# A change to a kernel

A Trainium2 kernel in raw Bass. Each change is traced through the code before it is run; then its result is given, and at the end why.

## The inputs

From the reference program:

~~~python
kernel_name = 'mk_hybrid_d1_jaxref_r8_9f4598'
~~~

The reference program's inputs, by name, type and shape:

~~~text
L0_attn_a_x: float32 [8, 512, 128]
L0_attn_a_W_attn: float32 [128, 384]
L0_attn_a_b_attn: float32 [384]
L0_attn_a_W_proj: float32 [128, 128]
L0_attn_a_b_proj: float32 [128]
L0_attn_b_WQ: float32 [128, 128]
L0_attn_b_WK: float32 [128, 128]
L0_attn_b_WV: float32 [128, 128]
L0_ffn_expert_sel: float32 [64, 128]
L0_ffn_keys: float32 [64, 128, 128]
L0_ffn_values: float32 [64, 128, 128]
~~~

## The kernel

This version passes the check below. Parts that the changes do not touch are left out, as marked.

~~~python
from contextlib import ExitStack
from collections import deque
from itertools import count, zip_longest
import concourse.bass as bass
from concourse import mybir
F32 = mybir.dt.float32
BF16 = mybir.dt.bfloat16
I32 = mybir.dt.int32
U32 = mybir.dt.uint32
ALU = mybir.AluOpType
ACT = mybir.ActivationFunctionType
AX = mybir.AxisListType
ENG = mybir.EngineType
P = 128
B, T, C = 8, 512, 128
TT = T // P
NT = B * TT
NH, HD = 16, 8
NP = NH // 2
NE, TOPK = 64, 4
ROWS = B * T * TOPK
HALF = B // 2
PAGES = 128
assert PAGES * P >= ROWS // 2 + NE * (P - 1)
G = 4
U = 6
GROUPS = PAGES // G
# ... lines 28 to 33 left out
ROOT_STEPS = 3
EPS = 1e-5
SCALE_A = float(HD) ** -0.5
SCALE_B = float(C) ** -0.5
NEG = -1e30
JOBS = [
    (0, 1, "XT", 2), (0, 4, "Q", 2),
    (1, 0, "MROW1", 0), (1, 2, "K", 2), (1, 4, "RK", -2),
    (2, 1, "Y0", -1), (2, 3, "Y1", -1),
    (3, 0, "Y2", -1), (3, 2, "Y3", -1), (3, 4, "YT", -1),
    (4, 1, "PJ", -1), (4, 4, "TB", -2), (5, 0, "MROW0", 1),
# ... lines 45 to 61 stand in the diff
LAST_IT_B = B + 1
WIN = 192
OUTSIDE = T - WIN
# ... lines 65 to 68 left out
def steps_beside(it, place):
    out = []
    for part, table in BESIDE.items():
        before = sum(n for i in table for p, n in enumerate(table[i]) if (i, p) < (it, place))
        if it in table:
# ... lines 74 to 76 left out
    return 1 if (layer, half) in BESIDE else 2
def bank_numbers():
    n, out = [0] * 8, {}
    for it in range(-1, LAST_IT_B + 1):
        for bank, name, off in BJOBS:
# ... lines 82 to 101 left out
    for it in range(FIRST_IT, LAST_IT + 1):
        for k in range(8):
            yield it, k
def build(nc, x_d, w_d, bcol_d, wproj_d, bproj_d, trig_row_d, trig_col_d, wqkv_b_d, esel_d, keys_d, values_d, out_d):
    job = job_numbers()
    bjob = bank_numbers()
    with ExitStack() as ctx:
        def sb(name, shape, dt=F32):
            return ctx.enter_context(nc.sbuf_tensor(name, shape, dt))
        def sem(name):
            return ctx.enter_context(nc.semaphore(name))
# ... lines 113 to 131 left out
        vaug = sb("v_aug", [P, 2, TT, NH, 32])
# ... lines 133 to 137 left out
        bqk = sb("b_qk", [P, 2])
# ... lines 139 to 160 left out
        xnt = sb("xnt", [P, 2, T + 32])
        ropea = sb("rope_a", [P, 2, T])
# ... lines 163 to 170 left out
        mt = sb("max_t", [32, 2, T], BF16)
        yrc = sb("y_recip", [P, NH])
        ytwo = sb("y_tok_and_t", [P, 2, T])
        ytok = ytwo[:, 0, :].rearrange("p (t c) -> p t c", t=TT)
        yt2 = ytwo[:, 1, :]
# ... lines 176 to 178 left out
        ntt = sb("xn1_t", [P, T])
        sg = sb("sigmoid", [P, TT, NE])
# ... lines 181 to 185 left out
        msum = sb("chosen", [P, TT, NE], BF16)
# ... lines 187 to 218 left out
        qt, kt = (ropea[:, 0, :], ropea[:, 1, :]), (ropeb[:, 0, :], ropeb[:, 1, :])
# ... lines 220 to 225 left out
        pairs = sb("strip_pairs", [P, 15])
        four = sb("four_strips", [P, TT])
# ... lines 228 to 235 stand in the diff
        in_x_rest = sem("in_x_rest")
        in_w_later = sem("in_w_later")
# ... lines 238 to 245 stand in the diff
        ln1 = sem("ln1")
        rotated = sem("rotated")
# ... lines 248 to 256 left out
        s1_free = sem("s1_free")
# ... lines 258 to 304 left out
        NPOS = 16
# ... lines 306 to 311 stand in the diff
        def apart(layer, expert_step):
            table = BESIDE.get((layer, 1 - layer), {})
            for s in range(sum(sum(places) for places in table.values()), STEPS):
# ... lines 315 to 321 stand in the diff
                                  skip_runtime_bounds_check_because="the page table holds columns of experts")[1]
        block = ctx.enter_context(nc.Block())
        @block.sync
        def _(sp):
            sp.dma_start(x[:, 0:TT, :], x_d.rearrange("(t p) c -> p t c", p=P)[:, 0:TT, :]).then_inc(in_x, 16)
            for dst, src in ((w[:, :], w_d), (bcol[:, :], bcol_d), (trig_col[:, :], trig_col_d),
                             (yt2[:, 0:2 * C], trig_row_d.unsqueeze(0).broadcast_to([P, 2 * C]))):
                sp.dma_start(dst, src).then_inc(in_w, 16)
            for dst, src in ((wproj[:, :], wproj_d), (bproj[:, :], bproj_d.unsqueeze(0).broadcast_to([P, C])),
                             (wb[:, :], wqkv_b_d), (esel[:, :], esel_d)):
                sp.dma_start(dst, src).then_inc(in_w_later, 16)
            sp.dma_start(x[:, TT:, :], x_d.rearrange("(t p) c -> p t c", p=P)[:, TT:, :]).then_inc(in_x_rest, 16)
            sp.wait_ge(consts_v, NCONSTV)
# ... lines 335 to 340 left out
            def write_parts(b):
# ... lines 342 to 351 left out
                sp.wait_ge(act_split, 4 * b + 4)
                write(partm, (3, 5), (1, 5))
                sp.wait_ge(pool_split, 4 * b + 4)
                write(partl, (6,), (0,))
            def load_parts(g):
                b, hf, s = g // 2, g % 2, g % 4
                sp.wait_ge(parts_out, 192 * (b + 1))
                sp.wait_ge(rows_init, 160)
                if g >= 4:
                    sp.wait_ge(s2_ready, 20 * (g - 3))
                hs = slice(8 * hf, 8 * hf + 8)
                sp.dma_start(qs[:, s, :, :], qd[b % 2, hs].rearrange("(r h) q n -> (h q) r n", h=2)).then_inc(qk_landed[s], 16)
                sp.dma_start(kk[:, s, :, :], kd[b % 2, hs].rearrange("(r h) q n -> (h q) r n", h=2)).then_inc(qk_landed[s], 16)
# ... lines 365 to 371 stand in the diff
                    sp.dma_start(qs[64 * hb + 32:64 * hb + 36, s, :, :],
                                 md[s].rearrange("(r h q) n -> h q r n", h=2, q=4)[hb]).then_inc(mrow_landed[s], 16)
            def expert_weights(dst, src, lo, hi):
                sp.dma_start(dst[:, C * lo:C * hi].rearrange("p (e n) -> p e n", e=hi - lo),
                             src[lo:hi].rearrange("e p n -> p e n")).then_inc(ew_in, 16)
            def freed_weights(s):
                sp.wait_ge(s2_ready, 20 * (4 * B // 2 - 3 + s))
# ... lines 379 to 399 left out
            def expert_rows(layer, half):
# ... lines 401 to 404 left out
                for s in range(GROUPS + AHEAD):
# ... lines 406 to 411 left out
                    if s >= AHEAD:
                        n = group_number(layer, half, s - AHEAD)
                        sp.wait_ge(y_done, n + 1)
                        sp.dma_start(result_d[layer][half].rearrange("(n g p) c -> n p g c", g=G, p=P)[s - AHEAD],
# ... lines 416 to 419 left out
            for half in range(2 * B):
                if half % 2 or half >= 2 * B - 2:
                    lo = TT * (half // 2) if half < 2 * B - 2 else 2 * half
                    sp.wait_ge(combined, 16 * B + 8 * (half + 1))
                    sp.dma_start(out_d.rearrange("(t p) c -> p t c", p=P)[:, lo:2 * half + 2, :], x[:, lo:2 * half + 2, :]).then_inc(done_out, 16)
            sp.wait_ge(done_out, 16 * (B + 1))
# ... lines 426 to 434 stand in the diff
                if p == 0 and u == 0:
# ... lines 436 to 439 left out
                def block(hb, pair, j, at):
                    rows, n = slice(64 * hb, 64 * hb + 64), T - P * j
                    return pe.matmul(ps[:, v % 2, at:at + n], kk[rows, s, pair, P * j:P * j + P], qs[rows, s, pair, P * j:T],
# ... lines 443 to 446 left out
                else:
                    hb, blocks = KQ_UNITS[u]
                    for n, (j, at) in enumerate(blocks):
                        mm = block(hb, p, j, at)
                        if n == len(blocks) - 1:
                            mm.then_inc(s2_ready, 1)
                        yield mm
            def scores_qk(pr, u):
                g, p = pr // 4, pr % 4
                s = g % 4
# ... lines 457 to 465 stand in the diff
                                     start=first, stop=False)
# ... lines 467 to 472 left out
                else:
                    hb, blocks = QK_UNITS[u]
                    for order, (i, at) in enumerate(blocks):
                        yield block(hb, p, i, 0, P * (i + 1), at, order == 0)
# ... lines 477 to 479 left out
            def scores(kq, qk):
                for _ in zip_longest(kq, qk):
                    pass
            def values(grp, j):
# ... lines 484 to 490 stand in the diff
                        pe.wait_ge(rotated, 14)
                for q in range(4):
                    hb = q % 2
                    r, at = (hb, 2048 + 256 * (q // 2)) if j == 2 else (q // 2, 1024 * hb + {0: 0, 1: 512, 3: 896}[j])
                    mm = pe.matmul(ps[32 * q:32 * q + 32, 6, P * j:T],
                                   vaug[:, b % 2, j, 4 * (grp % 4) + q, :],
                                   prob[:, grp % 2, r, at:at + T - P * j], start=(j == 0), stop=(j == 3))
                if j == 3:
                    mm.then_inc(pv_done, 1)
            def logits(bank):
                for t in range(TT):
                    mm = pe.matmul(bank[:, NE * t:NE * t + NE], ntt[:, P * t:P * t + P], esel[:, :], start=True, stop=True)
                return mm
            def ranks(bank, layer, b):
                pe.wait_ge(msum_done, B * layer + b + 1)
                for t in range(TT):
                    o = bank[:, NE * t:NE * t + NE]
# ... lines 508 to 510 left out
                for t in range(TT):
                    mm = pe.matmul(bank[:, NE * TT:NE * TT + NE], onesb[:, :], msum[:, t, :], start=(t == 0), stop=(t == TT - 1))
                return mm
            def page_table(bank, layer, half):
                pe.wait_ge(own_seq, 5 * (2 * layer + half) + 5)
# ... lines 516 to 522 stand in the diff
                        mm = pe.transpose(miscb[:, P * i:P * i + P], mhigh[:, i, :], identb[:, :])
                elif name in ("XT", "NT", "YT"):
                    src = {"XT": xn0, "NT": xn1, "YT": ytok}[name]
                    if name != "YT":
                        pe.wait_ge(xn0_done if name == "XT" else xn1_done, TT * b + TT)
                    if name == "NT":
                        src = xn1[:, b % 2]
                    for t in range(TT):
                        mm = pe.transpose(misc[:, P * t:P * t + P], src[:, t, :], ident[:, :])
                elif name in ("Q", "K"):
                    pe.wait_ge(rotated, 12)
                    mm = pe.matmul(misc, wqk[:, "QK".index(name), :], xnt[:, b % 2, 0:T], start=True, stop=True)
                elif name == "V":
                    for t in range(TT):
                        mm = pe.matmul(misc[:, P * t:P * t + P], xnt[:, b % 2, P * t:P * t + P], w[:, 4 * C:], start=True, stop=True)
                elif name[0] == "Y":
                    i = int(name[1])
                    for n in range(4):
                        mm = pe.transpose(misc[:, P * n:P * n + P], yts[:, b % 2, n, P * i:P * i + P], ident[:, :])
                elif name == "PJ":
                    for t in range(TT):
                        mm = pe.matmul(misc[:, P * t:P * t + P], yt2[:, P * t:P * t + P], wproj[:, :], start=True, stop=True)
                elif name == "LG":
                    mm = logits(misc)
                elif name == "RK":
# ... lines 548 to 560 stand in the diff
                            pe.wait_ge(bank_free[i], max(n for k, n in bjob.values() if k == i) + 1)
                def bank_wait(done, n):
                    emptied = n if e_depth(layer, half) == 1 or n % GROUPS < 2 else n - 1
                    if emptied > 0 and n >= 2:
                        pe.wait_ge(done, emptied)
                if s < GROUPS:
# ... lines 567 to 569 left out
                    for i in range(G):
                        mm = pe.transpose(ps[:, e_bank(0, layer, half, n), P * i:P * i + P], xin[:, G * (n % U) + i, :], ident[:, :])
                    mm.then_inc(t1_ready, 1)
                if s >= 2:
                    cols = column_of(ENG.PE, half, G * (s - 2))
                if 1 <= s <= GROUPS:
# ... lines 576 to 580 left out
                    for i in range(G):
                        mm = pe.matmul(ps[:, e_bank(2, layer, half, n), P * i:P * i + P], ktile[:, v, P * i:P * i + P], xtt[:, v, P * i:P * i + P],
                                       start=True, stop=True)
                    mm.then_inc(h_ready, 1)
                if s >= 2:
# ... lines 586 to 589 left out
                    for i in range(G):
                        mm = pe.matmul(ps[:, e_bank(4, layer, half, n), P * i:P * i + P], hidt[:, v, P * i:P * i + P], vw[:, bass.ds(cols[i], C)],
# ... lines 592 to 613 left out
            def attention_b(name, b):
                bank, n = bjob[name, b]
                o = ps[:, bank, :]
                if n:
                    pe.wait_ge(bank_free[bank], n)
                elif bank < 6:
                    pe.wait_ge({1: t1_done, 3: h_done, 5: y_done}[bank], GROUPS * e_depth(0, 1))
# ... lines 621 to 627 stand in the diff
                        mm = pe.transpose(o[:, P * t:P * t + P], xn0[:, t, :], ident[:, :])
                elif name == "NT":
                    pe.wait_ge(ln3, 13 * b + 13)
                    for t in range(TT):
                        mm = pe.transpose(o[:, P * t:P * t + P], xn1[:, b % 2, t, :], ident[:, :])
                elif name == "Q":
                    pe.wait_ge(*evacuated("XT", b))
                    mm = pe.matmul(o, wb[:, 0:C], xnt[:, b % 2, 32:32 + T], start=True, stop=True)
                elif name == "K":
                    mm = pe.matmul(o, wb[:, C:2 * C], xnt[:, b % 2, 0:T], start=True, stop=True)
                elif name == "V":
                    for t in range(TT):
                        mm = pe.matmul(o[:, P * t:P * t + P], xnt[:, b % 2, P * t:P * t + P], wb[:, 2 * C:], start=True, stop=True)
                elif name == "VO":
                    pe.wait_ge(strip_seq, 5 * b + 5)
                    for t in range(TT):
                        at = P * ((t + 1) % TT)
                        mm = pe.matmul(o[64:65, at:at + P], outside[:, t:t + 1], wb[:, 2 * C:], start=True, stop=True)
                elif name == "LG":
                    pe.wait_ge(*evacuated("NT", b))
                    mm = logits(o)
                elif name == "RK":
                    mm = ranks(o, 1, b)
                elif name == "TB":
                    mm = page_table(o, 1, b // HALF)
                elif name[0] == "S":
                    pe.wait_ge(*evacuated("Q", b))
                    pe.wait_ge(*evacuated("K", b))
                    for t in (int(name[1]), int(name[2])):
                        at, n = WIN * (t % 2), min(WIN, T - P * t)
                        mm = pe.matmul(o[:, at:at + n], qt[b % 2][:, P * t:P * t + P], kt[b % 2][:, P * t:P * t + n],
# ... lines 659 to 686 left out
            for it in range(-1, LAST_IT_B + 1):
# ... lines 688 to 705 left out
                attend(it, "RK")
# ... lines 707 to 710 left out
                attend(it, "TB")
                beside(it, 13)
            apart(1, expert_step)
            for s in range(STEPS):
                expert_step(1, 1, s)
# ... lines 716 to 722 stand in the diff
                half, j = 2 * i // FILLS, i % (FILLS // 2)
                n = 2 * PAGES * P // FILLS
                act.dma_start(sorted_d[half][n * j:n * j + n, :].rearrange("(a p r) c -> p a (r c)", p=P, r=8),
                              zeros.unsqueeze(1).broadcast_to([P, n // (8 * P), 8 * C])).then_inc(filled[half], 16)
            def expert_step(layer, half, s):
# ... lines 728 to 740 left out
                if s >= 2:
# ... lines 742 to 745 left out
                    nc.scalar.copy(yout[:, G * (n % U):G * (n % U) + G, :],
                                   ps[:, e_bank(4, layer, half, n), :].rearrange("p (g n) -> p g n", g=G)).then_inc(y_done, 1)
            for it, k in slots():
                pr = 8 * it + k
                for u in range(5):
                    if 0 <= pr < B * NP:
# ... lines 752 to 755 left out
                        nc.scalar.activation(prob[:, grp % 2, pr % 2, PROB_AT[u]:PROB_AT[u] + T], ps[:, v % 2, :], ACT.Exp,
                                             scale=SCALE_A).then_inc(exp_done, 1)
                    if u == 4 and k % 2 and 0 <= pr - 3 < B * NP:
                        grp = (pr - 3) // 2
# ... lines 760 to 805 stand in the diff
                        for n in range(2):
                            nc.scalar.copy(parth[:, n, :], ropea[:, n, :]).then_inc(act_split, 1)
                    if (k, u) == (3, 2) and 0 <= it + 2 < B:
                        b = it + 2
                        for n in range(2):
                            act.wait_ge(pool_split, 4 * b + 1 + n)
                            nc.scalar.copy(partm[:, n, :], ropeb[:, n, :]).then_inc(act_split, 1)
# ... lines 813 to 824 stand in the diff
                    fill(4 * (it + 1) + k // 2)
            def bank_take(name, b):
                bank, n = bjob[name, b]
                act.wait_ge(bank_ready[bank], n + 1)
                return ps[:, bank, :], bank_free[bank]
            def attention_b(name, b):
                if name == "E":
                    act.wait_ge(nrow_done, b + 1)
                    nc.scalar.activation(probw[:, b % 2, :, WIN], nrow[:, b % 2, :], ACT.Exp)
# ... lines 834 to 840 left out
                o, free = bank_take(name, b)
# ... lines 842 to 853 left out
                elif name == "LG":
                    act.wait_ge(top_seq, 12 * (B + b - 1) + 9)
                    nc.scalar.activation(sg[:, :, :].rearrange("p t e -> p (t e)"), o[:, 0:TT * NE], ACT.Exp,
                                         scale=-1.0).then_inc(free, 1)
# ... lines 858 to 874 left out
            for it in range(-1, LAST_IT_B + 1):
# ... lines 876 to 887 left out
                attend(it, "Q")
                beside(it, 7)
                attend(it, "V")
# ... lines 891 to 897 left out
                expert_step(1, 1, s)
# ... lines 899 to 905 stand in the diff
                    if t % 2:
# ... lines 907 to 914 left out
                nc.vector.tensor_scalar(rs[:, :], mv[:, :, 1], EPS, None, ALU.add).then_inc(seq, 1)
# ... lines 916 to 924 left out
            def inverse_root(rs, b, seq, rstd):
                q = 3 * ROOT_STEPS * next(roots)
                dve.wait_ge(seq, 13 * b + 9)
                nc.vector.tensor_scalar(guess[:, :].bitcast(I32), rs[:, :].bitcast(I32), -0.5, ROOT_BITS,
                                        ALU.mult, ALU.add).then_inc(root_seq, 1)
                for i in range(ROOT_STEPS):
                    dve.wait_ge(root_seq, q + 3 * i + 1)
                    nc.vector.scalar_tensor_tensor(out=slope[:, :], in0=rs[:, :], scalar=-0.5, in1=guess[:, :],
                                                   op0=ALU.mult, op1=ALU.mult).then_inc(root_seq, 1)
                    dve.wait_ge(root_seq, q + 3 * i + 2)
                    nc.vector.tensor_tensor(slope[:, :], slope[:, :], guess[:, :], ALU.mult).then_inc(root_seq, 1)
                    dve.wait_ge(root_seq, q + 3 * i + 3)
                    last = i == ROOT_STEPS - 1
                    nc.vector.scalar_tensor_tensor(out=(rs if last else guess)[:, :], in0=slope[:, :], scalar=1.5, in1=guess[:, :],
                                                   op0=ALU.add, op1=ALU.mult).then_inc(rstd if last else root_seq, 1)
            def maxima(pr, u):
                p = pr % 4
# ... lines 942 to 948 stand in the diff
                    out, src = mx[:, 1, first:first + 3:2], bank.rearrange("p (h n) -> p h n", h=2)
# ... lines 950 to 954 left out
                nc.vector.tensor_reduce(out, src, AX.X, ALU.max).then_inc(s1_free, 1)
            def max_parts(g):
                q = 5 * g
                high = mhigh.rearrange("p t (h s) -> p t h s", s=4)
# ... lines 959 to 965 stand in the diff
                nc.vector.tensor_scalar(mcut[:, 1:, :, 0], mx[:, 1:, :], -1.0, None, ALU.mult).then_inc(mrow_seq, 1)
# ... lines 967 to 971 left out
            def rotate_weights():
                for n in range(2):
                    at = 6 * n
                    for m in range(2):
                        nc.vector.tensor_tensor(wrot[:, m, :], w[:, C * (2 * n + m):C * (2 * n + m + 1)], trig_row[:, m, :],
                                                ALU.mult).then_inc(rotated, 1)
                    dve.wait_ge(rotated, at + 2)
                    nc.vector.tensor_tensor(wqk[:, n, :], wrot[:, 0, :], wrot[:, 1, :], ALU.add).then_inc(rotated, 1)
                    for m in range(2):
                        nc.vector.tensor_tensor(brot[:, m:m + 1], bcol[:, 2 * n + m:2 * n + m + 1], trig_col[:, m:m + 1],
                                                ALU.mult).then_inc(rotated, 1)
                    dve.wait_ge(rotated, at + 5)
                    nc.vector.tensor_tensor(bqk[:, n:n + 1], brot[:, 0:1], brot[:, 1:2], ALU.add).then_inc(rotated, 1)
                    dve.wait_ge(rotated, at + 6)
                nc.vector.tensor_copy(bvrep, bcol[:, 4:5].broadcast_to([P, P])).then_inc(rotated, 1)
            def projected_bias():
                dve.wait_ge(in_w_later, 16 * 4)
# ... lines 989 to 1002 stand in the diff
                if b:
                    dve.wait_ge(top_seq, q)
                nc.vector.tensor_scalar(sg[:, :, :], sg[:, :, :], -1.0, -1.0, ALU.mult, ALU.add).then_inc(top_seq, 1)
                yield 0.4
                dve.wait_ge(top_seq, q + 1)
                for t in range(TT):
                    nc.vector.max(best[:, t, :], sg[:, t, :]).then_inc(top_seq, 1)
                    if t % 2:
                        yield 0.5
                for t in range(TT):
                    dve.wait_ge(top_seq, q + 2 + t)
                    nc.vector.max_index(idx8[:, t, :], best[:, t, :], sg[:, t, :]).then_inc(top_seq, 1)
                    if t % 2:
                        yield 0.6
                dve.wait_ge(top_seq, q + 9)
                nc.vector.tensor_copy(idxf[:, :, :], idx8[:, :, 0:TOPK]).then_inc(top_seq, 1)
                yield 0.7
                nc.vector.reciprocal(best[:, :, :], best[:, :, :]).then_inc(top_seq, 1)
                dve.wait_ge(top_seq, q + 11)
                nc.vector.tensor_scalar(top[:, TT * (b % B):TT * (b % B) + TT, :], best[:, :, :], -1.0, None, ALU.mult).then_inc(top_seq, 1)
                yield 0.8
                if b:
                    dve.wait_ge(prod_done, b)
                nc.vector.tensor_tensor(oh[:, :, :, :].rearrange("p t s e -> p (t s) e"),
                                        iota_e[:, :].unsqueeze(1).broadcast_to([P, TT * TOPK, NE]),
                                        idxf[:, :, :].rearrange("p t s -> p (t s)").unsqueeze(2).broadcast_to([P, TT * TOPK, NE]),
                                        ALU.is_equal).then_inc(oh_done, 1)
                yield 1.2
            def chosen(b, rank_sem, rank_n):
                dve.wait_ge(oh_done, b + 1)
                with nc.allow_low_precision(reason="0 and 1 are exact"):
                    nc.vector.tensor_tensor(two, oh[:, :, 0:2, :], oh[:, :, 2:4, :], ALU.add).then_inc(two_done, 1)
                    yield 0.6
                    if b:
                        dve.wait_ge(rank_sem, rank_n)
                    dve.wait_ge(two_done, b + 1)
                    nc.vector.tensor_tensor(msum[:, :, :], two[:, :, 0, :], two[:, :, 1, :], ALU.add).then_inc(msum_done, 1)
                yield 0.3
# ... lines 1041 to 1114 left out
            def page_columns(b, bank, free):
                at = PAGES * (b % B // HALF)
                nc.vector.tensor_scalar(tile_e[0:1, at:at + PAGES], bank[0:1, 0:PAGES], float(C), None, ALU.mult).then_inc(free, 1)
# ... lines 1118 to 1182 left out
            def finish(*works):
                for work in works:
                    for _ in work:
                        pass
            def advance(work, n):
                for _ in range(n):
                    next(work)
            def between_maxima(us):
                while waiting and us > 0:
                    took = next(waiting[0], None)
                    if took is None:
                        waiting.popleft()
# ... lines 1195 to 1202 stand in the diff
                post, last, nxt = it - 1, it - 2, it + 3
                for u in range(5):
# ... lines 1205 to 1210 left out
                    if at == (0, 2) or at == (4, 2):
                        finish(parts_work)
# ... lines 1213 to 1219 stand in the diff
                            owner_work = owners(last)
                            waiting.append(owner_work)
                    if at in ((2, 1), (2, 3), (3, 0), (3, 2)) and 0 <= post < B:
                        head_outputs({(2, 1): 0, (2, 3): 1, (3, 0): 2, (3, 2): 3}[at], post)
                    if at == (2, 4):
# ... lines 1225 to 1235 stand in the diff
                        send_work = destinations(last)
                        waiting.append(send_work)
                    if at == (4, 3):
                        finish(owner_work)
# ... lines 1240 to 1247 stand in the diff
                            stats0_work = ln_stats(x[:, TT * nxt:TT * nxt + TT, :], st0, mv0, rs0, nxt, ln0, 9, xn0_done)
                            waiting.append(stats0_work)
                    if at == (5, 4):
                        finish(stats0_work)
# ... lines 1252 to 1266 left out
            def score_rows(b):
                for pair in ("S01", "S23"):
                    o, free = bank_take(pair, b)
# ... lines 1270 to 1323 left out
            for b in range(-1, LAST_IT_B + 1):
# ... lines 1325 to 1358 left out
                if route:
                    finish(choice)
                beside(b, 8)
                if route:
                    if r:
# ... lines 1364 to 1370 stand in the diff
                beside(b, 9)
# ... lines 1372 to 1374 left out
                if route:
                    bank, n = bjob["RK", r]
                    place_rows = positions(B + r, ps[:, bank, :], bank_ready[bank], n + 1, bank_free[bank], n + 1)
# ... lines 1378 to 1384 left out
                if route:
                    position_products(B + r)
                    finish(destinations(B + r))
                    if there_is("TB", r):
                        o, free = bank_take("TB", r)
# ... lines 1390 to 1401 left out
        def _(pool):
# ... lines 1403 to 1444 left out
            def norm(b, mv, rs, rstd, dst, done):
                pool.wait_ge(rstd, b + 1)
                for t in range(TT):
                    g.tensor_scalar(dst[:, t, :], x[:, TT * b + t, :], mv[:, t, 0:1], rs[:, t:t + 1],
                                    ALU.subtract, ALU.mult).then_inc(done, 1)
            pool.wait_ge(consts_v, NCONSTV)
            for it, k in slots():
# ... lines 1452 to 1458 left out
                if k == 6 and 0 <= it + 3 < B:
                    b = it + 3
# ... lines 1461 to 1467 stand in the diff
                    pool.wait_ge(exp_done, 5 * pr + 5)
                    pb = prob[:, (pr // 2) % 2, pr % 2, :]
# ... lines 1470 to 1493 left out
                if 0 <= b < B:
                    if k == 3:
# ... lines 1496 to 1498 left out
                        g.tensor_tensor(prods[0], oh[:, :, :, :],
                                        rpos[:, :, :].unsqueeze(2).broadcast_to([P, TT, TOPK, NE]), ALU.mult).then_inc(prod_done, 1)
                b, c = scatter_chunk(it, k)
                if 0 <= b < B:
# ... lines 1503 to 1507 left out
                    for n in (2 * c, 2 * c + 1):
                        scatter(b, n)
                        if it >= B + 1:
# ... lines 1511 to 1517 stand in the diff
                            pattern=[[0, 3], [1, WIN]], channel_multiplier=-1).then_inc(band_made, 1)
# ... lines 1519 to 1573 left out
~~~

## The check

Each version is built for the chip and then run in the instruction-level simulator with its race detector on. The run must end, and the outputs must be finite and agree with the reference within bounds. A version can fail by a data race, a semaphore race, a deadlock, NaN or inf, wrong values, a read of memory that it has not written, or a refusal by the build. The simulator fills memory that was never written with NaN and refuses most reads of bytes that still belong to an earlier tile.

## Change 1, to the kernel above

~~~diff
--- before.py
+++ after.py
@@ -45,17 +45,19 @@
     (5, 1, "V", 1),
     (6, 4, "NT", -1), (7, 1, "LG", -1),
 ]
+NEEDS = {"Q": "XT", "K": "XT", "V": "XT", "YT": "Y3", "PJ": "YT", "LG": "NT"}
 SLOT_US = 0.8
 FIRST_IT, LAST_IT = -3, B + 2
 def there_is(name, b):
     return 0 <= b < B and (name != "TB" or b % HALF == HALF - 1)
 def job_numbers():
-    n, out = 0, {}
+    n, out = [0, 0], {}
     for it in range(FIRST_IT, LAST_IT + 1):
-        for _, _, name, off in JOBS:
+        for order, (_, _, name, off) in enumerate(JOBS):
             if there_is(name, it + off):
-                out[name, it + off] = n
-                n += 1
+                at = 1 if it >= B else order % 2
+                out[name, it + off] = at, n[at]
+                n[at] += 1
     return out
 BJOBS = [(1, "S01", 0), (3, "S23", 0), (5, "NT", -1), (6, "LG", -1), (7, "P01", 0), (1, "P23", 0), (3, "XT", 1), (5, "O", 0),
          (6, "Q", 1), (7, "K", 1), (1, "RK", -1), (3, "V", 1), (5, "VO", 1), (6, "TB", -1)]
@@ -228,8 +230,8 @@
         outside = sb("outside_sums", [P, TT])
         rinv = sb("row_inv_b", [P, TT])
         ps = ctx.enter_context(nc.psum_tensor("ps", [P, 8, 512], F32))
-        misc = ps[:, 7, :]
-        miscb = ps[0:32, 7, :].bitcast(BF16)
+        misc_banks = (ps[:, 2, :], ps[:, 7, :])
+        misc_bytes = (ps[0:32, 2, :].bitcast(BF16), ps[0:32, 7, :].bitcast(BF16))
         pv = ps[:, 6, :]
         in_x = sem("in_x")
         in_w = sem("in_w")
@@ -238,8 +240,8 @@
         consts = sem("consts")
         consts_v = sem("consts_v")
         rows_init = sem("rows_init")
-        misc_ready = sem("misc_ready")
-        misc_free = sem("misc_free")
+        misc_ready = [sem(f"misc_ready{i}") for i in range(2)]
+        misc_free = [sem(f"misc_free{i}") for i in range(2)]
         ln0 = sem("ln0")
         xn0_done = sem("xn0_done")
         xn1_done = sem("xn1_done")
@@ -306,6 +308,14 @@
         BANDS = 6
         def scatter_chunk(it, k):
             return (it - 2, k - 5) if k >= 5 else (it - 3, k + 3)
+        def made(name, b):
+            at, n = job[name, b]
+            return misc_ready[at], n + 1
+        def emptied(name, b):
+            at, n = job[name, b]
+            return misc_free[at], n + 1
+        def misc_of(name, b):
+            return misc_banks[job[name, b][0]]
         def evacuated(name, b):
             bank, n = bjob[name, b]
             return bank_free[bank], n + 1
@@ -315,7 +325,7 @@
                 expert_step(layer, 1 - layer, s)
         def table_made(layer, half):
             b = HALF * half + HALF - 1
-            return evacuated("TB", b) if layer else (misc_free, job["TB", b] + 1)
+            return evacuated("TB", b) if layer else emptied("TB", b)
         def column_of(engine, half, page):
             at = PAGES * half + page
             return nc.values_load_multi_w_load_instructions(tile_e[0:1, at:at + G], (engine,), min_val=0, max_val=C * (NE - 1),
@@ -365,7 +375,7 @@
             def max_rows(g):
                 name = ("MROW1" if g % 2 else "MROW0", g // 2)
                 s = g % 4
-                sp.wait_ge(misc_free, job[name] + 1)
+                sp.wait_ge(*emptied(*name))
                 sp.dma_start(md[s], mt[:, g % 2, :]).then_inc(mrow_out[g % 2], 16)
                 sp.wait_ge(mrow_out[g % 2], 16 * (g // 2 + 1))
                 for hb in range(2):
@@ -426,9 +436,9 @@
         @block.tensor
         def _(pe):
             def begin(name, b):
-                n = job[name, b]
+                at, n = job[name, b]
                 if n:
-                    pe.wait_ge(misc_free, n)
+                    pe.wait_ge(misc_free[at], n)
             def scores_kq(pr, u):
                 g, p = pr // 4, pr % 4
                 s = g % 4
@@ -457,9 +467,9 @@
                 if p == 0 and u == 0:
                     pe.wait_ge(qk_landed[s], 32 * (g // 4 + 1))
                 n = 5 * pr + u
-                if n >= 4:
-                    pe.wait_ge(s1_free, n - 3)
-                bank = ps[:, 2 + n % 4, :]
+                if n >= 3:
+                    pe.wait_ge(s1_free, n - 2)
+                bank = ps[:, 3 + n % 3, :]
                 def block(hb, pair, i, lo, hi, at, first):
                     rows = slice(64 * hb, 64 * hb + 64)
                     return pe.matmul(bank[:, at:at + hi - lo], qs[rows, s, pair, P * i:P * i + P], kk[rows, s, pair, lo:hi],
@@ -484,7 +494,7 @@
                 b = grp // 4
                 if j == 0:
                     pe.wait_ge(sel_done, 2 * grp + 2)
-                    pe.wait_ge(misc_free, job["V", b] + 1)
+                    pe.wait_ge(*emptied("V", b))
                     if grp:
                         pe.wait_ge(pv_evac, grp)
                     else:
@@ -516,7 +526,11 @@
                 return pe.matmul(bank[0:1, 0:PAGES], owner[:, :], ident[:, :], start=True, stop=True)
             def run(name, b):
                 begin(name, b)
+                misc = misc_of(name, b)
+                if name in NEEDS:
+                    pe.wait_ge(*emptied(NEEDS[name], b))
                 if name[:4] == "MROW":
+                    miscb = misc_bytes[job[name, b][0]]
                     g = 2 * b + (name == "MROW1")
                     pe.wait_ge(mrow_seq, 5 * g + 5)
                     for i in range(TT):
@@ -548,13 +562,14 @@
                     mm = ranks(misc, 0, b)
                 elif name == "TB":
                     mm = page_table(misc, 0, b // HALF)
-                mm.then_inc(misc_ready, 1)
+                mm.then_inc(misc_ready[job[name, b][0]], 1)
             def expert_step(layer, half, s):
                 if s == 0:
                     pe.wait_ge(*table_made(layer, half))
                     if (layer, half) == (0, 0):
                         pe.wait_ge(exp_done, 5 * B * NP)
                         pe.wait_ge(s1_free, 5 * B * NP)
+                        pe.wait_ge(misc_free[0], max(n for at, n in job.values() if at == 0) + 1)
                         pe.wait_ge(ew_in, 16 * 10)
                     if layer and e_depth(layer, half) == 2:
                         for i in (1, 3, 5):
@@ -621,7 +636,7 @@
                 elif bank == 6:
                     pe.wait_ge(pv_evac, 4 * B)
                 else:
-                    pe.wait_ge(misc_free, len(job))
+                    pe.wait_ge(*emptied("RK", B - 1))
                 if name == "XT":
                     pe.wait_ge(ln2, 13 * b + 13)
                     for t in range(TT):
@@ -716,7 +731,8 @@
         @block.scalar
         def _(act):
             def take(name, b):
-                act.wait_ge(misc_ready, job[name, b] + 1)
+                act.wait_ge(*made(name, b))
+                return misc_of(name, b), emptied(name, b)[0]
             def fill(i):
                 if i == 0:
                     act.wait_ge(zeros_made, 1)
@@ -760,46 +776,50 @@
                         b = grp // 4
                         act.wait_ge(pv_done, grp + 1)
                         if b >= 2:
-                            act.wait_ge(misc_ready, job["Y3", b - 2] + 1)
+                            act.wait_ge(*made("Y3", b - 2))
                         nc.scalar.copy(yts[:, b % 2, grp % 4, :], pv).then_inc(pv_evac, 1)
                     if (k, u) == (1, 0) and 0 <= it < B:
                         g = 2 * it + 1
                         take("MROW1", it)
+                        bank, free = misc_bytes[job["MROW1", it][0]], emptied("MROW1", it)[0]
                         if g >= 2:
                             act.wait_ge(mrow_out[1], 16 * (g // 2))
-                        nc.scalar.copy(mt[:, 1, :], miscb[:, 0:T]).then_inc(misc_free, 1)
+                        nc.scalar.copy(mt[:, 1, :], bank[:, 0:T]).then_inc(free, 1)
                     if (k, u) == (0, 1) and 0 <= it + 2 < B:
-                        take("XT", it + 2)
-                        nc.scalar.copy(xnt[:, it % 2, 0:T], misc).then_inc(misc_free, 1)
+                        bank, free = take("XT", it + 2)
+                        if it >= 0:
+                            act.wait_ge(*made("V", it))
+                        nc.scalar.copy(xnt[:, it % 2, 0:T], bank).then_inc(free, 1)
                     if (k, u) in ((0, 4), (1, 2)) and 0 <= it + 2 < B:
                         b, n = it + 2, k
-                        take("QK"[n], b)
+                        bank, free = take("QK"[n], b)
                         act.wait_ge(rotated, 12)
                         if b:
                             act.wait_ge(pool_split, 4 * b)
                         if b >= 5:
                             act.wait_ge(dest_seq, 2 * (b - 5) + 1)
-                        nc.scalar.activation(ropea[:, n, :], misc, ACT.Identity, bias=bqk[:, n:n + 1]).then_inc(misc_free, 1)
+                        nc.scalar.activation(ropea[:, n, :], bank, ACT.Identity, bias=bqk[:, n:n + 1]).then_inc(free, 1)
                     if (k, u) == (5, 1) and 0 <= it + 1 < B:
                         b = it + 1
-                        take("V", b)
+                        bank, free = take("V", b)
                         if b >= 2:
                             act.wait_ge(pv_done, 4 * (b - 2) + 4)
-                        nc.scalar.copy(vaug[:, b % 2, :, :, 0:HD], misc.rearrange("p (t h d) -> p t h d", t=TT, h=NH)
-                                       ).then_inc(misc_free, 1)
+                        nc.scalar.copy(vaug[:, b % 2, :, :, 0:HD], bank.rearrange("p (t h d) -> p t h d", t=TT, h=NH)
+                                       ).then_inc(free, 1)
                     if (k, u) == (6, 4) and 0 <= it - 1 < B:
-                        take("NT", it - 1)
-                        nc.scalar.copy(ntt[:, :], misc).then_inc(misc_free, 1)
+                        bank, free = take("NT", it - 1)
+                        nc.scalar.copy(ntt[:, :], bank).then_inc(free, 1)
                     if (k, u) == (7, 1) and 0 <= it - 1 < B:
                         b = it - 1
-                        take("LG", b)
+                        bank, free = take("LG", b)
                         if b:
                             act.wait_ge(top_seq, 12 * (b - 1) + 9)
-                        nc.scalar.activation(sg[:, :, :].rearrange("p t e -> p (t e)"), misc[:, 0:TT * NE], ACT.Exp,
-                                             scale=-1.0).then_inc(misc_free, 1)
+                        nc.scalar.activation(sg[:, :, :].rearrange("p t e -> p (t e)"), bank[:, 0:TT * NE], ACT.Exp,
+                                             scale=-1.0).then_inc(free, 1)
                     if (k, u) == (2, 3) and 0 <= it + 2 < B:
                         b = it + 2
-                        act.wait_ge(misc_free, job["K", b] + 1)
+                        act.wait_ge(*emptied("Q", b))
+                        act.wait_ge(*emptied("K", b))
                         act.wait_ge(rows_init, 160)
                         if b:
                             act.wait_ge(parts_out, 192 * b)
@@ -813,12 +833,13 @@
                     if (k, u) == (5, 0) and 0 <= it + 1 < B:
                         g = 2 * it + 2
                         take("MROW0", it + 1)
+                        bank, free = misc_bytes[job["MROW0", it + 1][0]], emptied("MROW0", it + 1)[0]
                         if g >= 2:
                             act.wait_ge(mrow_out[0], 16 * (g // 2))
-                        nc.scalar.copy(mt[:, 0, :], miscb[:, 0:T]).then_inc(misc_free, 1)
+                        nc.scalar.copy(mt[:, 0, :], bank[:, 0:T]).then_inc(free, 1)
                     if (k, u) == (3, 4) and 0 <= it - 1 < B:
-                        take("YT", it - 1)
-                        nc.scalar.copy(yt2[:, :], misc).then_inc(misc_free, 1)
+                        bank, free = take("YT", it - 1)
+                        nc.scalar.copy(yt2[:, :], bank).then_inc(free, 1)
                 for s in early_steps(it, k):
                     expert_step(0, 0, s)
                 if k % 2 == 0 and 0 <= 4 * (it + 1) + k // 2 < FILLS:
@@ -899,7 +920,8 @@
         @block.vector
         def _(dve):
             def take(name, b):
-                dve.wait_ge(misc_ready, job[name, b] + 1)
+                dve.wait_ge(*made(name, b))
+                return misc_of(name, b), emptied(name, b)[0]
             def ln_stats(src, st, mv, rs, b, seq, each=13, applied=None):
                 for t in range(TT):
                     nc.vector.bn_stats(st[:, t, :], src[:, t, :]).then_inc(seq, 1)
@@ -942,7 +964,7 @@
                 if p == 0 and u == 0 and pr:
                     dve.wait_ge(mrow_seq, 5 * (pr // 4 - 1) + 3)
                 n = 5 * pr + u
-                bank = ps[:, 2 + n % 4, :]
+                bank = ps[:, 3 + n % 3, :]
                 dve.wait_ge(s1_ready, n + 1)
                 if u == 4:
                     first = 2 * p if p % 2 == 0 else 2 * p - 1
@@ -959,7 +981,7 @@
                 dve.wait_ge(s1_free, 20 * g + 20)
                 nc.vector.tensor_reduce(mx[:, 2, :], mblock[:, :, 0:3], AX.X, ALU.max).then_inc(mrow_seq, 1)
                 if g:
-                    dve.wait_ge(misc_ready, job["MROW0" if g % 2 else "MROW1", (g - 1) // 2] + 1)
+                    dve.wait_ge(*made("MROW0" if g % 2 else "MROW1", (g - 1) // 2))
                 nc.vector.tensor_scalar(mcut[:, 0, :, 0], mblock[:, :, 3], -1.0, None, ALU.mult).then_inc(mrow_seq, 1)
                 yield 0.6
                 dve.wait_ge(mrow_seq, q + 1)
@@ -989,14 +1011,14 @@
                 dve.wait_ge(bias_ready, 1)
                 nc.vector.tensor_tensor(bproj[:, :], bproj[:, :], pv[:, 0:C], ALU.add).then_inc(rotated, 1)
             def head_outputs(i, b):
-                take(f"Y{i}", b)
-                m = misc.rearrange("p (h d) -> p h d", h=NH)
+                bank, free = take(f"Y{i}", b)
+                m = bank.rearrange("p (h d) -> p h d", h=NH)
                 if i or b:
-                    dve.wait_ge(misc_free, job[f"Y{i}", b])
+                    dve.wait_ge(*(emptied(f"Y{i - 1}", b) if i else emptied("Y3", b - 1)))
                 nc.vector.reciprocal(yrc[:, :], m[:, :, HD]).then_inc(yrc_done, 1)
                 dve.wait_ge(yrc_done, 4 * b + i + 1)
                 nc.vector.tensor_tensor(ytok[:, i, :].rearrange("p (h d) -> p h d", h=NH), m[:, :, 0:HD],
-                                        yrc[:, :].unsqueeze(2).broadcast_to([P, NH, HD]), ALU.mult).then_inc(misc_free, 1)
+                                        yrc[:, :].unsqueeze(2).broadcast_to([P, NH, HD]), ALU.mult).then_inc(free, 1)
             def choose(b, exp_done_sem, exp_done_n):
                 q = 12 * b
                 dve.wait_ge(exp_done_sem, exp_done_n)
@@ -1195,8 +1217,8 @@
                     else:
                         us -= took
             def route(b):
-                yield from choose(b, misc_free, job["LG", b] + 1)
-                yield from chosen(b, misc_ready, job["RK", b - 1] + 1 if b else 0)
+                yield from choose(b, *emptied("LG", b))
+                yield from chosen(b, *(made("RK", b - 1) if b else (None, 0)))
             parts_work = route_work = place_work = owner_work = stats1_work = stats0_work = send_work = ()
             for it, k in slots():
                 pr = 8 * it + k + NP
@@ -1213,7 +1235,7 @@
                     if at == (1, 3):
                         finish(route_work)
                     if at == (1, 4) and 0 <= last < B:
-                        place_work = positions(last, misc, misc_ready, job["RK", last] + 1, misc_free, job["RK", last] + 1)
+                        place_work = positions(last, misc_of("RK", last), *made("RK", last), *emptied("RK", last))
                         next(place_work)
                         waiting.append(place_work)
                         if there_is("TB", last):
@@ -1225,11 +1247,11 @@
                         finish(place_work)
                     if at == (4, 1) and 0 <= post < B:
                         b = post
-                        take("PJ", b)
+                        bank, free = take("PJ", b)
                         dve.wait_ge(xb_done, b + 1)
-                        nc.vector.tensor_tensor(x[:, TT * b:TT * b + TT, :], misc.rearrange("p (t c) -> p t c", t=TT),
-                                                x[:, TT * b:TT * b + TT, :], ALU.add).then_inc(misc_free, 1)
-                        dve.wait_ge(misc_free, job["PJ", b] + 1)
+                        nc.vector.tensor_tensor(x[:, TT * b:TT * b + TT, :], bank.rearrange("p (t c) -> p t c", t=TT),
+                                                x[:, TT * b:TT * b + TT, :], ALU.add).then_inc(free, 1)
+                        dve.wait_ge(*emptied("PJ", b))
                         stats1_work = ln_stats(x[:, TT * b:TT * b + TT, :], st1, mv1, rs1, b, ln1, 9, xn1_done)
                         waiting.append(stats1_work)
                     if at == (4, 0) and 0 <= last < B:
@@ -1240,8 +1262,7 @@
                     if at == (4, 4):
                         finish(stats1_work, send_work)
                         if there_is("TB", last):
-                            take("TB", last)
-                            page_columns(last, misc, misc_free)
+                            page_columns(last, *take("TB", last))
                         if 0 <= nxt < B:
                             if nxt:
                                 dve.wait_ge(in_x_rest, 16)
@@ -1364,7 +1385,7 @@
                         bank, n = bjob["RK", r - 1]
                         finish(chosen(B + r, bank_ready[bank], n + 1))
                     else:
-                        finish(chosen(B, misc_ready, len(job)))
+                        finish(chosen(B, *made("RK", B - 1)))
                 if prepare:
                     o, free = bank_take("K", nxt)
                     nc.vector.tensor_copy(kt[nxt % 2], o).then_inc(free, 1)
@@ -1461,7 +1482,7 @@
                     pool.wait_ge(ln0, 9 * b + 9)
                     g.tensor_tensor(rs0[:, :], rs0[:, :], mhalf[:, :], ALU.pow).then_inc(rstd0, 1)
                     if b:
-                        pool.wait_ge(misc_ready, job["XT", b - 1] + 1)
+                        pool.wait_ge(*made("XT", b - 1))
                     norm(b, mv0, rs0, rstd0, xn0, xn0_done)
                 pr = 8 * it + k
                 if 0 <= pr < B * NP:
@@ -1511,7 +1532,7 @@
                             rest()
             pool.wait_ge(pv_done, 4 * B)
             g.memset(band, 1.0).then_inc(band_made, 1)
-            pool.wait_ge(misc_ready, job["Y3", B - 1] + 1)
+            pool.wait_ge(*made("Y3", B - 1))
             g.memset(probw[:, :, :, WIN + 1:], 0.0).then_inc(band_made, 1)
             pool.wait_ge(band_made, 1)
             g.affine_select(out=band, in_=band, compare_op=ALU.is_ge, fill=0.0, base=0,
~~~

### Trace

1. Hunks in order.
- `NEEDS` is added. `job_numbers` gives (bank index, number), alternating by position in `JOBS`, with index 1 for `it >= B`.
- `misc` becomes PSUM banks 2 and 7, with byte views of partitions 0-31. `misc_ready` and `misc_free` become pairs.
- New helpers are `made`, `emptied` and `misc_of`. `table_made` and `max_rows` use them.
- `begin` waits on one bank only. QK scores move from banks 2-5 to 3-5.
- `values`, `run` and `then_inc` follow the job's bank.
- `expert_step` gains a wait on `misc_free[0]`. `attention_b` on bank 7 waits for `emptied("RK", B - 1)`, formerly `len(job)`.
- The ACT evacuations, DVE evacuations and Pool waits are renamed. Some gain waits: `made("V", it)`, and `emptied` of both Q and K.

2. Numbers. Index 0 gets XT, MROW1, RK, Y1, Y3, PJ, MROW0, NT. Index 1 gets Q, K, Y0, Y2, YT, TB, V, LG. At it=-3 XT(-1) is absent, so nothing runs. At it=-2, XT(0) is (0,0), Q(0) is (1,0) and K(0) is (1,1). At it=-1, XT(1) is (0,1), Q(1) and K(1) are (1,2) and (1,3), MROW0(0) is (0,2), V(0) is (1,4). Each job increments its bank's ready and free by one, as before, and `begin` waits for n evacuations there. So each bank is strictly serial, and a count can be met in only one way.

3. QK ring. `bank = ps[:, 3 + n % 3, :]` with `pe.wait_ge(s1_free, n - 2)`. n=3 reuses bank 3 and waits for 1, the evacuation of n=0. n=100 reuses the bank of 97 and waits for 98. The last, n=319, waits for 317, so 316 is out. DVE reads the same expression. Bank 2 leaves the ring completely, so misc index 0 has it alone during attention.

4. Does the split lose an order that one queue of jobs gave? Q, K and V read `xnt`, and `NEEDS` waits for XT's evacuation. YT reads `ytok`, and waits for Y3. `head_outputs` makes Yi wait for Y(i-1) evacuated, so Y3 covers Y0 to Y2. PJ waits for YT, and LG for NT. RK has `msum_done`, TB has `own_seq`, and MROW has `mrow_seq`. Y itself shows no wait for `pv_evac`; its earlier `begin` gave only RK's DVE evacuation, so that wait must be in the left-out PE loop. The forward dependences close.

5. Are buffers overwritten while a job on the other bank still reads?
- `xnt[it % 2]`: `made("V", it)` was added, and Q(it), K(it) precede V on index 1.
- `yts`: the wait names Y3(b-2), on index 0, while Y0 and Y2 are on index 1. ACT took YT(b-2) at iteration b-1, and that count on `misc_ready[1]` includes both.
- `yt2`: YT(b) overwrites what PJ(b-1) reads. PE already passed `begin` of Y1(b), on PJ's bank, after PJ's evacuation.
- `ytok`: Y0(b) follows LG(b-2) on index 1, whose `begin` needed YT(b-2) out; YT(b-1) at iteration b is followed there by V and LG before Y0(b).
- `ntt`: NT(b) on index 0 follows LG(b-1) in PE order. The Trainium skill's TensorE page says matmuls complete in program order.
- `xn0`: Pool waits for `made("XT", b - 1)`.
- `mhigh`: DVE waits for the preceding MROW by its own bank.

6. The end of layer A. For it=8 and up every job takes index 1, bank 7. Index 0's last job is NT(6) at it=7. `expert_step(0, 0, 0)` waits for `max(n ...) + 1`, the whole total of `misc_free[0]`. Its consumers are in slot (6,4) of that iteration and do not need the experts. So bank 2 is empty when the experts take it, without a cycle. `made("Y3", B - 1)` before `probw` is cleared: all of Y0(7) to Y3(7) run at it=8 on index 1, so the count covers them.

7. Mixed engines on one free semaphore. Index 1 is freed by ACT (Q, K, YT, V, LG) and DVE (Y0, Y2, TB). Each next job begins only after the previous evacuation, so the increments are ordered. `positions` gets `*made("RK", last), *emptied("RK", last)`, matching its old argument order of semaphore and count twice.

8. `attention_b` on bank 7. Jobs at it=9 are RK(7) and then TB(7) at (4,4), so the last job on index 1 is TB(7), and the old `len(job)` covered it. The new wait covers only RK(7). Is K(0), the first bank 7 job of layer B, ordered after DVE's read of TB(7) in `page_columns`? PE has TB(7) earlier in program order. Q waits for XT(0) evacuated, and XT waits for `ln2` 13, from DVE work on x after layer A's combine, far after slot (4,4) of it=9 in DVE order. VectorE is a strict FIFO by the PSUM page of the Trainium skill. In addition `expert_step(0, 1, 0)` waits for `table_made(0, 1)`, which is `emptied("TB", 7)`; it is interleaved at the `beside` places, whose table is left out, so its position before K(0) is not shown. A direct wait is absent, but the data chain places the read first.

9. `chosen(B, *made("RK", B - 1))` guards `msum`, which RK(7) reads; TB reads `owner`, so the smaller count suffices. The `(None, 0)` arm for b=0 is unused because of `if b:`.

10. Legality. `misc_bytes` covers 32 partitions of bank 2 as bf16, the same shape as before on bank 7; only TensorE writes it and ACT reads it. Matmul outputs stay within 512 fp32. Two more semaphores are added. `max_rows` unpacks `name` as a tuple of name and batch, which fits `emptied`. `page_columns(last, *take("TB", last))` gets bank and free in order.

11. Deadlock by the shallower ring: PE at unit n needs DVE through n-3, while DVE's jobs in a slot need PE only to that slot's job. MROW1 at (1,0) needs `max_parts`, finished by DVE at (0,2). No cycle shows.

12. Weighing: the riskiest access is K(0) writing bank 7 with TB(7)'s wait no longer named. It is closed by the `ln2` chain, and probably by `table_made` as well. A race report there is the residual possibility. The remaining changes are paired one for one, so a pass is forecast.

Verdict before the run: it passes the check (chance of passing: 70 in 100).

### Result

The version passed the check. It also gave the right result on a Trainium2 chip.

## Why change 1 passed

A near version failed with a data race:

~~~text
RaceCondition: Single-core race (core 0)
WRITE(xnt) without proper synchronization with prior op READ(xnt) which is PE instruction #6, but this WRITE is only synchronized with PE instructions through #4.
Prior Instruction I-924 :  PE Matmult wait:S[rotated]>=12 out=[dt.float32@ps_set+3584:[[4096, 128], [1, 512]]] in=[dt.float32@xnt_set:[[1088, 128], [1, 512]], dt.float32@w_qk_set:[[256, 128], [1, 128]]] start_tensor_calc=True stop_tensor_calc=True tile_size=(128, 128) tile_position=(0, 0)  update:S[misc_ready1]++1
[cut]
~~~

From that version to this one:

~~~diff
--- before.py
+++ after.py
@@ -46,4 +46,5 @@
     (6, 4, "NT", -1), (7, 1, "LG", -1),
 ]
+NEEDS = {"Q": "XT", "K": "XT", "V": "XT", "YT": "Y3", "PJ": "YT", "LG": "NT"}
 SLOT_US = 0.8
 FIRST_IT, LAST_IT = -3, B + 2
@@ -527,4 +528,6 @@
                 begin(name, b)
                 misc = misc_of(name, b)
+                if name in NEEDS:
+                    pe.wait_ge(*emptied(NEEDS[name], b))
                 if name[:4] == "MROW":
                     miscb = misc_bytes[job[name, b][0]]
~~~

The easiest place to break is Q reading `xnt` right after XT. In the kernel before the change one `misc_free` count served every job, so `begin("Q", b)` waited for XT's evacuation, and ACT's `nc.scalar.copy(xnt[...])` came first. After the split, XT(0) is job (0,0) and Q(0) is (1,0): `begin` finds n = 0 and waits for nothing on bank 7.

The line that restores the order is `pe.wait_ge(*emptied(NEEDS[name], b))`, with `"Q": "XT"`. The near version lacks it and `NEEDS`. Its message names a PE matmul into `ps_set+3584` (bank 7, as 7 x 512 = 3584), reading `xnt_set` and `w_qk_set` from their starts and updating `misc_ready1`: the form of Q. The write is ordered only with PE through #4; the message does not name the writing instruction, but likely it is ACT's copy of XT(0), which waits for XT's four transposes.

The rule comes from the code and the message: two banks with separate counts no longer order every job after the evacuation that feeds it. For the other readers of `xnt`, K and V, and for YT, PJ and LG, the table names the same kind of wait; near runs without those single entries: not run.

The trace in hindsight. The forecast was right. Step 4 decided it: it names `NEEDS` as what makes Q, K and V wait for XT's evacuation, which is what the near version lost.

Step 5 is false in "PE already passed `begin` of Y1(b), on PJ's bank": for b = 7, Y1(7) runs at it=8 on index 1 (bank 7), while PJ(6) ran at it=7 on index 0 (bank 2). There the order comes from DVE, which waits `emptied("PJ", b)` before its later `head_outputs`, and from `"YT": "Y3"`.

Step 7's list for index 1 leaves out the jobs at it >= 8, which step 6 puts there: RK, Y1, Y3 and PJ, freed by DVE, and NT, freed by ACT; its argument from `begin` covers them too.

Step 4's `pv_evac` remark, step 6's "without a cycle" (the body of `early_steps` is not printed) and step 12's "probably" rested on left-out lines. The pass settles the race doubt of steps 8 and 12 for the simulator, and the chip gave the right result.

To carry over. When one serial chain of jobs with a single free count is split over two banks with separate counts, list each job that reads what another job's evacuation writes, and check for an explicit wait on that evacuation, starting with the first job on each bank, whose `begin` waits for nothing.
